# A change to a kernel

A Trainium2 kernel in raw Bass. Each change is traced through the code before it is run; then its result is given, and at the end why.

## The inputs

From the reference program:

~~~python
kernel_name = 'mk_decoder_postln_d1_seqx_r4_445c36'
~~~

The reference program's inputs, by name, type and shape:

~~~text
x: float32 [4, 512, 512]
ctx_1024: float32 [4, 512, 256]
L0_attn_log_decay: float32 [16]
L0_attn_Wq: float32 [512, 512]
L0_attn_Wk: float32 [512, 512]
L0_attn_Wv: float32 [512, 512]
L0_attn_Wo: float32 [512, 512]
L0_attn_Wg1: float32 [512, 32]
L0_attn_Wg2: float32 [32, 512]
L0_attn_norm_w: float32 [512]
L0_xattn_Wq: float32 [128, 256]
L0_xattn_bq: float32 [128]
L0_xattn_Wk: float32 [128, 256]
L0_xattn_bk: float32 [128]
L0_ffn_gate_w: float32 [512, 1536]
L0_ffn_up_w: float32 [512, 1536]
L0_ffn_down_w: float32 [1536, 512]
L0_ffn_gate_scale: float32 [1536]
L0_ffn_up_scale: float32 [1536]
L0_ffn_down_scale: float32 [512]
~~~

## The kernel

This version passes the check below. Parts that the changes do not touch are left out, as marked.

~~~python
from contextlib import ExitStack
import concourse.bass as bass
from concourse import mybir
F32 = mybir.dt.float32
F32R = mybir.dt.float32r
F16 = mybir.dt.float16
BF16 = mybir.dt.bfloat16
U32 = mybir.dt.uint32
I32 = mybir.dt.int32
ALU = mybir.AluOpType
ACT = mybir.ActivationFunctionType
AX_X = mybir.AxisListType.X
P = 128
B, N, D = 4, 512, 512
H, HD = 16, 32
C = N // P
K = D // P
G = K
J = P // HD
CTX = 256
KC = CTX // P
FF = 1536
FT = FF // P
# ... lines 24 to 27 left out
PA_USES = C + C + 2 * G
B5_USES = 1 + 3 * G
# ... lines 30 to 35 stand in the diff
          gate_w, up_w, down_w, gate_s, up_s, down_s, out):
    x_t = x.rearrange("b (t p) d -> (b t) p d", p=P)
# ... lines 38 to 43 left out
    with ExitStack() as top:
        def sem(name):
            return top.enter_context(nc.semaphore(name))
        def sb(name, shape, dt=F32, stack=top):
            return stack.enter_context(nc.sbuf_tensor(name, shape, dt))
        bank = [top.enter_context(nc.psum_tensor(f"bank{i}", [P, 512], F32)) for i in range(8)]
        ident = sb("ident", [P, P])
        wgu = sb("wgu", [P, 2, K, FF], F16)
        wdn = sb("wdn", [P, FT, D], BF16)
# ... lines 53 to 57 left out
        with ExitStack() as ph:
# ... lines 59 to 115 left out
            wv_loaded, wo_loaded = sem("wv_loaded"), sem("wo_loaded")
            FIRST, REST = slice(0, P), slice(P, D)
            small_loaded = sem("small_loaded")
            g1raw_loaded, g2raw_loaded, ldb_loaded, ldp_loaded = (
                sem("g1raw_loaded"), sem("g2raw_loaded"), sem("ldb_loaded"), sem("ldp_loaded"))
            const_done, iota_done, tables_done, masks_exp = (
                sem("const_done"), sem("iota_done"), sem("tables_done"), sem("masks_exp"))
            masks_done, ramps_done, wo_scaled = sem("masks_done"), sem("ramps_done"), sem("wo_scaled")
            wqk_loaded = {(w, i): sem(f"{w}_{i}_loaded") for w in ("wq", "wk") for i in ("first", "rest")}
# ... lines 125 to 130 stand in the diff
            raw_loaded = [sem(f"raw{i}_loaded") for i in range(2)]
            magic_exp, magic_ready, raw_added, prep_done = (
                sem("magic_exp"), sem("magic_ready"), sem("raw_added"), sem("prep_done"))
            pa_ps, xt_done, xth_done, qkv_done = sem("pa_ps"), sem("xt_done"), sem("xth_done"), sem("qkv_done")
            b5_ps, b5_done, g1h_done = sem("b5_ps"), sem("b5_done"), sem("g1h_done")
            qd_ready = sem("qd_ready")
            sc_ps, probs_done, pv_done, og_done = sem("sc_ps"), sem("probs_done"), sem("pv_done"), sem("og_done")
            state_step, sq_ready, ss_ps, ss_done = sem("state_step"), sem("sq_ready"), sem("ss_ps"), sem("ss_done")
            rs_ready, rs_wide_done, bc_ps, bc_done = sem("rs_ready"), sem("rs_wide_done"), sem("bc_ps"), sem("bc_done")
            oth_done, ot_done, wo_ps, y_done = sem("oth_done"), sem("ot_done"), sem("wo_ps"), sem("y_done")
# ... lines 141 to 155 left out
            SC_BANK = (2, 3, 6, 7)
# ... lines 157 to 167 left out
            def heads(b, nb):
                st = []
                for g in range(G):
# ... lines 171 to 183 stand in the diff
                        st.append(("prep", b, (2, 5)[g // 2]))
                    st.append(("k",) + later)
                    if g >= 1:
                        st.append(("heads_back", b, g - 1))
                    for c in range(C):
# ... lines 189 to 193 left out
                        if c == 1 and g >= 1:
                            st.append(("ot", b, g - 1))
                    st += [("gated", b, g), ("k_turned",) + later, ("prep", b, (1, 3, 4, 6)[g])]
                return st
# ... lines 198 to 211 stand in the diff
                weights = st.index(("k", b, g)) + 1
# ... lines 213 to 227 stand in the diff
                    stage(*st)
                with eng.Fori(0, B - 1) as i:
# ... lines 230 to 254 left out
        with ExitStack() as ph:
            def s2(name, shape, dt=F32):
                return sb(name, shape, dt, ph)
# ... lines 258 to 263 left out
            tanh_scale, fuse_scale, back = s2("tanh_scale", [P, FT]), s2("fuse_scale", [P, FT]), s2("back", [P, FT])
            sc = s2("sc", [P, 6, FT])
            norms = s2("norms", [P, 2 * FT])
            ct_hi, ct_lo = s2("ct_hi", [P, KC, N], F32R), s2("ct_lo", [P, KC, N], F32R)
            qk_hi, qk_lo = s2("qk_hi", [P, 2, N], F32R), s2("qk_lo", [P, 2, N], F32R)
            x1n = s2("x1n", [P, C, D])
# ... lines 270 to 276 stand in the diff
            x1t_hi, x1t_lo = s2("x1t_hi", [P, K, N], F32R), s2("x1t_lo", [P, K, N], F32R)
            x2n = s2("x2n", [P, C, D])
            x2k = s2("x2k", [P, C, D])
            x2t_hi, x2t_lo = s2("x2t_hi", [P, K, N], F16), s2("x2t_lo", [P, K, N], F16)
            fu_hi, fu_lo = s2("fu_hi", [P, FT, N], F16), s2("fu_lo", [P, FT, N], F16)
            th, tu, fu = s2("th", [P, 2, N]), s2("tu", [P, 2, N]), s2("fu", [P, 2, N])
            y3 = s2("y3", [P, C, D])
            down_b = s2("down_b", [P, D])
            xw_loaded, cn_loaded = sem("xw_loaded"), sem("cn_loaded")
            sc_loaded, xb_loaded, down_loaded = sem("sc_loaded"), sem("xb_loaded"), sem("down_loaded")
            x1_loaded = [sem(f"x1n{t}_loaded") for t in range(C)]
# ... lines 288 to 295 stand in the diff
            mv2_ready, ve2_ready, rstd2_ready = sem("mv2_ready"), sem("ve2_ready"), sem("rstd2_ready")
            x2_ready, x2k_ready = sem("x2_ready"), sem("x2k_ready")
            g_ps, u_ps, th_done, tu_done, gu_done = sem("g_ps"), sem("u_ps"), sem("th_done"), sem("tu_done"), sem("gu_done")
            fhi_done, flo_done, dn_ps, dn_done = sem("fhi_done"), sem("flo_done"), sem("dn_ps"), sem("dn_done")
# ... lines 300 to 306 stand in the diff
                i, f4, k = n // (3 * K), n // K % 3, n % K
                dst = (fu_hi, fu_lo)[n // FT][:, n % FT, :].bitcast(BF16)
                return dst, wgu[:, i, k, f4 * 512:(f4 + 1) * 512]
# ... lines 310 to 326 left out
                return XP_USES * b + n + 1
            def xp_read(b, n):
# ... lines 329 to 335 stand in the diff
                for f in range(FT + C):
                    if fi is not None:
                        if f < FT:
# ... lines 339 to 403 left out
            def gpsimd_phase2(pool):
# ... lines 405 to 411 left out
                def x_stage(b, st):
# ... lines 413 to 418 left out
                    elif st[0] == "squares":
                        pool.wait_ge(og_done, 1 + B * G)
                        dst, w = sq_piece(st[1])
# ... lines 422 to 427 left out
                def inner_tile(i, f):
                    if 1 <= f <= C:
                        t = f - 1
                        pool.wait_ge(x2_ready, i * C + t + 1)
                        nc.gpsimd.tensor_tensor(x2k[:, t, :], x2n[:, t, :], one[:].to_broadcast([P, D]), ALU.mult
                                                ).then_inc(x2k_ready, 1)
                    pool.wait_ge(fhi_done, i * FT + f + 1)
                    nc.gpsimd.tensor_tensor(fu_lo[:, f, :], fu[:, f % 2, :], fu_hi[:, f, :], ALU.subtract
# ... lines 436 to 441 stand in the diff
                        rstd_op(mv3, ve3, rstd3, t, mv3_ready, ve3_ready, rstd3_ready, n)
                def tail(i):
                    rstd_op(mv3, ve3, rstd3, C - 1, mv3_ready, ve3_ready, rstd3_ready, (i + 1) * C)
                return x_stage, inner_tile, down_tile, tail
            def scalar_phase2(act):
                def high(b, n, dst, src, **kw):
                    act.wait_ge(xp_ps, xp_result(b, n))
                    nc.scalar.activation(dst, src, **kw).then_inc(xhi_done, 1)
                def blocks(b, n):
                    return xp(b, n)[:].rearrange("p (k c) -> p k c", k=K)
                def x_stage(b, st):
                    if st[0] == "weights":
                        act.wait_ge(xw_ps, 1)
                        for i in range(2):
                            nc.scalar.activation(xw_hi[:, i, :, :],
                                                 bank[0][:, i * CTX:(i + 1) * CTX].rearrange("p (k c) -> p k c", k=KC),
                                                 ACT.Copy, scale=(-1.0, 1.0)[i]).then_inc(xwh_done, 1)
# ... lines 459 to 472 stand in the diff
                    elif st[0] == "qk":
                        for i in range(2):
                            high(b, QK + i, qk_hi[:, i, :], xp(b, QK + i)[:], func=ACT.Identity, bias=xb[:, i:i + 1])
# ... lines 476 to 507 left out
            def tensor_phase2(pe):
                def column_norms():
                    pe.wait_ge(const2, 3)
                    pe.wait_ge(og_done, 1 + B * G)
# ... lines 512 to 521 stand in the diff
                            mm = nc.tensor.matmul(bank[4][:, col:col + 1], sq_piece(n)[0][:, f * P:(f + 1) * P],
                                                  ones[:], start=True, stop=True)
                    mm.then_inc(norms_done, 1)
                def three(out_, a_hi, a_lo, b_hi, b_lo, ks):
                    for k in ks:
                        for q, (a, bb) in enumerate(((a_hi, b_hi), (a_hi, b_lo), (a_lo, b_hi))):
                            mm = nc.tensor.matmul(out_, a(k), bb(k), start=(k == 0 and q == 0),
# ... lines 529 to 594 left out
                def inner_tile(i, f):
                    if f == 0:
                        pe.wait_ge(xp_done, xp_read(i, X2T + C - 1))
                    pe.wait_ge(gu_done, i * FT + f + 1)
                    for w, (first_bank, ready) in enumerate(((0, g_ps), (2, u_ps))):
                        for k in range(K):
                            for q, xt in enumerate((x2t_hi, x2t_lo)):
                                mm = nc.tensor.matmul(bank[first_bank + f % 2][:], wgu[:, w, k, f * P:(f + 1) * P],
                                                      xt[:, k, :], start=(k + q == 0), stop=(k == K - 1 and q == 1))
                        mm.then_inc(ready, 1)
                def down_tile(i, t):
                    if t == 0:
# ... lines 607 to 619 stand in the diff
                def small(ins):
                    step[0] += 1
# ... lines 622 to 633 left out
                def finish_scales():
                    dve.wait_ge(sqrt_done, 1)
                    small(nc.vector.tensor_scalar(sc[:, 4, :], sc[:, 2, :], D * 1.1, None, ALU.mult))
# ... lines 637 to 649 stand in the diff
                        ins = nc.vector.tensor_tensor(dst, src, hi, ALU.subtract)
                    elif bias is None:
                        ins = nc.vector.scalar_tensor_tensor(out=dst, in0=src, scalar=scale, in1=hi, op0=ALU.mult,
# ... lines 653 to 663 left out
                def x_stage(b, st):
                    if st[0] == "weights":
# ... lines 666 to 671 left out
                        for i in range(2):
                            src = bank[0][:, i * CTX:(i + 1) * CTX].rearrange("p (k c) -> p k c", k=KC)
# ... lines 674 to 677 left out
                        dve.drain().then_inc(xw_done, 2)
                        dve.wait_ge(sc_loaded, 32)
                        nc.vector.tensor_scalar(tanh_scale[:], gs[:], 0.5 / X2_SCALE, None, ALU.mult
                                                ).then_inc(scales_done, 1)
                    elif st[0] == "norms":
# ... lines 683 to 694 stand in the diff
                    elif st[0] == "qk":
                        for i in range(2):
# ... lines 697 to 701 left out
                    elif st[0] == "en":
                        for m in st[1:]:
# ... lines 704 to 709 stand in the diff
                            dve.wait_ge(einv_ready, b * C + m + 1)
                            nc.vector.tensor_scalar(att[:, m, :], att[:, m, :], einv[:, m:m + 1], None, ALU.mult
# ... lines 712 to 736 left out
                def inner_tile(i, f):
                    n = i * FT + f + 1
                    dve.wait_ge(th_done, n)
                    nc.vector.scalar_tensor_tensor(out=tu[:, f % 2, :], in0=th[:, f % 2, :], scalar=1.0,
                                                   in1=bank[f % 2][:], op0=ALU.add, op1=ALU.mult).then_inc(tu_done, 1)
                    dve.wait_ge(tu_done, n)
                    dve.wait_ge(u_ps, n)
                    dve.wait_ge(flo_done, n)
# ... lines 745 to 750 stand in the diff
                                            ALU.subtract, ALU.mult).then_inc(out_ready, 1)
                def stats3(i, t):
                    n = i * C + t + 1
                    dve.wait_ge(y3_ready, n)
                    nc.vector.bn_stats(bst3[:], y3[:, t, :])
                    dve.drain()
                    nc.vector.bn_aggr(mv3[:, t, :], bst3[:]).then_inc(mv3_ready, 1)
# ... lines 758 to 773 stand in the diff
        with nc.Block() as block:
            @block.sync
            def _(sp):
                def load_x(b, t):
                    sp.wait_ge(x1_stored[t], 16 * b)
                    sp.dma_start(xy[:, t, :], x_t[b * C + t]).then_inc(x_loaded[t], 16)
                def load_y(b, t):
# ... lines 781 to 789 stand in the diff
                                  ).then_inc(wqk_loaded[w, "rest"], 16)
                sp.dma_start(nw_p[:], nw.rearrange("(k p) -> p k", p=P), allow_slow_non_contiguous=True
# ... lines 792 to 796 left out
                sp.dma_start(wo_raw, wo.rearrange("(k p) n -> p k n", p=P)).then_inc(wo_loaded, 16)
                def load_raw(b, r):
                    n = b * PREP + r
                    if r < 6:
                        src = (gate_t, up_t)[r // 3][b, :, (r % 3) * 512:(r % 3 + 1) * 512]
                    else:
                        src = down_t[b * 3 + (r - 6)]
                    sp.wait_ge(prep_done, n + 1 if r == 0 else n)
                    sp.dma_start(raw[:, r % 2, :], src).then_inc(raw_loaded[r % 2], 16)
                def store_x1(b, c):
                    sp.wait_ge(x1_ready, b * C + c + 1)
                    sp.dma_start(x1_dram[b * C + c], xy[:, c, :]).then_inc(x1_stored[c], 16)
                def stage(name, b, *a):
                    if name == "x":
                        t = a[0]
                        sp.wait_ge(pa_ps, pa_result(b, t))
# ... lines 813 to 823 stand in the diff
                            load_raw(b + 1, 1)
                    elif name == "scores" and a[0] == 1:
                        if not isinstance(b, int):
                            for t in range(C):
                                load_x(b + 1, t)
                        else:
# ... lines 830 to 839 stand in the diff
                def set_up(part):
                    if part == 0:
# ... lines 842 to 850 left out
                        pool.sem_inc(prep_done, 1)
# ... lines 852 to 858 stand in the diff
                    elif part == 4:
# ... lines 860 to 865 left out
                    elif part == 5:
                        pool.wait_ge(wg_hi_done, 3)
# ... lines 868 to 878 stand in the diff
                        return
                    if name == "wo":
                        for k in range(K):
                            pool.wait_ge(wvo_hi_done, K + k + 1)
                            nc.gpsimd.tensor_tensor(w_lo["wo"][:, k, :], wo_raw[:, k, :], f32v(w_hi["wo"][:, k, :]),
                                                    ALU.subtract).then_inc(wlo_done, 1)
                    elif name == "prep":
                        r = a[0]
                        pool.wait_ge(magic_ready, b * PREP + r + 1)
                        piece = raw[:, r % 2, :]
                        nc.gpsimd.tensor_tensor(piece, piece, magic[:, r % 2, :], ALU.add).then_inc(raw_added, 1)
                        pool.wait_ge(raw_added, b * PREP + r + 1)
                        if r < 6:
                            dst = wgu[:, r // 3, b, (r % 3) * 512:(r % 3 + 1) * 512]
# ... lines 893 to 895 left out
                    elif name == "q_decay":
                        g = a[0]
                        m = b * G + g
                        if g == 1:
                            pool.wait_ge(og_done, 1 + b * G)
# ... lines 901 to 905 left out
                        nc.gpsimd.tensor_tensor(
                            qd[:, g % 2, :, :], qf[:, g % 2, P:N].rearrange("p (c s) -> p c s", c=C - 1),
                            qdec[:, g, :].unsqueeze(1).to_broadcast([P, C - 1, P]), ALU.mult).then_inc(qd_ready, 1)
                    elif name == "ss":
# ... lines 910 to 916 stand in the diff
                        nc.gpsimd.tensor_tensor(var_e[:, c:c + 1], mv[:, c, 1:2], eps_tile[:], ALU.add
# ... lines 918 to 922 left out
            @block.scalar
# ... lines 924 to 929 stand in the diff
                            act.dma_start(ldp[j * HD:(j + 1) * HD, :],
                                         ld.rearrange("(g j) -> j g", j=J)[j:j + 1, :].to_broadcast([HD, G]),
                                         allow_slow_non_contiguous=True).then_inc(ldp_loaded, 16)
                    elif part == 3:
                        act.wait_ge(ramps_done, 3)
                        act.wait_ge(ldp_loaded, 16 * J)
                        nc.scalar.activation(kdec_t[:], ldb[:], ACT.Exp, scale=ramp_p[:, 0:1])
                        for g in range(G):
# ... lines 938 to 943 stand in the diff
                        return
                    if name == "masks":
# ... lines 946 to 1016 left out
            def _(pe):
# ... lines 1018 to 1036 left out
                def stage(name, b, *a):
# ... lines 1038 to 1051 left out
                    elif name in ("q", "k"):
# ... lines 1053 to 1060 left out
                        for k in range(K):
                            for i, (wt, xt) in enumerate(((w_hi, xt_hi), (w_hi, xt_lo), (w_lo, xt_hi))):
                                mm = nc.tensor.matmul(bank[n % 2][:], wt["w" + name][:, k, g * P:(g + 1) * P],
                                                      xt[:, k, :], start=(k + i == 0), stop=(k == K - 1 and i == 2))
                        mm.then_inc(pa_ps, 1)
                    elif name == "v":
                        t = a[0]
                        n = V0 + t
# ... lines 1069 to 1082 stand in the diff
                                mm = nc.tensor.matmul(bank[5][:], wt[:, k, :], xt[:, k, :],
                                                      start=(k + i == 0), stop=(k == K - 1 and i == 1))
                        mm.then_inc(b5_ps, 1)
                    elif name == "scores":
# ... lines 1087 to 1090 left out
                        if g == 0:
                            pe.wait_ge(y_done, 1 + C * b)
                        for c in range(C):
                            ch = slice(c * P, (c + 1) * P)
                            for j in range(J):
                                r = slice(j * HD, (j + 1) * HD)
                                mm = nc.tensor.matmul(bank[SC_BANK[j]][:, ch], kf[r, ch], qf[r, g % 2, ch],
# ... lines 1098 to 1131 left out
                    elif name == "ss":
                        g = a[0]
                        pe.wait_ge(sq_ready, b * G + g + 1)
                        for c in range(C):
                            mm = nc.tensor.matmul(bank[4][:, c * J:(c + 1) * J], osq[:, c, :], head_rows[:],
                                                  start=True, stop=True)
                        mm.then_inc(ss_ps, 1)
                    elif name == "heads_back":
                        g = a[0]
                        pe.wait_ge(rs_wide_done, b * G + g + 1)
                        if g < G - 1:
                            pe.wait_ge(b5_done, b5_read(b, b5_use("state", g + 1)))
                        elif isinstance(b, int) and b == B - 1:
                            pe.wait_ge(b5_done, b5_read(b, b5_use("gate", g)))
                        else:
                            pe.wait_ge(b5_done, b5_read(b + 1, b5_use("g1", 0)))
                        for c in range(C):
                            mm = nc.tensor.transpose(bank[5][:, c * P:(c + 1) * P], rs_wide[:, c, :], ident[:])
                        mm.then_inc(bc_ps, 1)
# ... lines 1151 to 1157 stand in the diff
                        if c >= 2:
                            pe.wait_ge(y_done, 1 + b * C + c - 1)
                        for k in range(K):
                            if c == 0 and k == K - 1:
                                pe.wait_ge(ot_done, b * G + G)
                            for i, (ot, wt) in enumerate(((ot_hi, w_hi), (ot_hi, w_lo), (ot_lo, w_hi))):
                                mm = nc.tensor.matmul(bank[6 + c % 2][:], ot[:, k, c * P:(c + 1) * P], wt["wo"][:, k, :],
                                                      start=(k + i == 0), stop=(k == K - 1 and i == 2))
                        mm.then_inc(wo_ps, 1)
                run(pe, stage, *tensor_phase2(pe))
            @block.vector
            def _(dve):
# ... lines 1170 to 1175 left out
                def set_up(part):
                    if part == 0:
# ... lines 1178 to 1183 left out
                        for t in range(C):
                            dve.sem_inc(x1_stored[t], 16)
# ... lines 1186 to 1193 left out
                    elif part == 1:
                        in_two_parts(1, "wq", wq_raw, "first", FIRST)
# ... lines 1196 to 1204 stand in the diff
                    elif part == 5:
                        dve.wait_ge(g1raw_loaded, 64)
# ... lines 1207 to 1217 left out
                def x1(b, c):
                    dve.wait_ge(rstd_ready, b * C + c + 1)
                    nc.vector.tensor_scalar(xy[:, c, :], xy[:, c, :], mv[:, c, 0:1], rstd[:, c:c + 1],
                                            ALU.subtract, ALU.mult).then_inc(x1_ready, 1)
                def stage(name, b, *a):
# ... lines 1223 to 1235 left out
                    elif name == "x":
# ... lines 1237 to 1239 left out
                        nc.vector.tensor_tensor(xt_lo[sl], bank[x_bank(b, t)][:].rearrange("p (k c) -> p k c", k=K),
                                                f32v(xt_hi[sl]), ALU.subtract).then_inc(xt_done, 1)
                    elif name == "g1":
                        dve.wait_ge(g1h_done, b + 1)
                        q = slice(HD, 2 * HD)
# ... lines 1245 to 1251 stand in the diff
                        g = a[0]
                        dve.wait_ge(sc_ps, b * G + g + 1)
# ... lines 1254 to 1258 left out
                    elif name == "state":
                        g = a[0]
                        m = b * G + g
                        dve.wait_ge(b5_ps, b5_result(b, b5_use("state", g)))
# ... lines 1263 to 1268 left out
                        for c in range(1, C - 1):
                            dve.wait_ge(state_step, 2 * m + c)
                            nc.vector.scalar_tensor_tensor(
                                out=state[:, c, :], in0=state[:, c - 1, :], scalar=qdec[:, g, P - 1:P],
                                in1=state[:, c, :], op0=ALU.mult, op1=ALU.add
                                ).then_inc((state_step, b5_done)[c // (C - 2)], 1)
# ... lines 1275 to 1281 stand in the diff
                                                       scalar=1.0, in1=bank[4][:], op0=ALU.add, op1=ALU.mult
                                                       ).then_inc(og_done, 1)
# ... lines 1284 to 1298 left out
                    elif name == "out":
                        c = a[0]
                        n = b * C + c + 1
                        dve.wait_ge(wo_ps, 1 + n)
# ... lines 1303 to 1316 stand in the diff
        'L0_xattn_bk', 'L0_ffn_gate_w', 'L0_ffn_up_w', 'L0_ffn_down_w', 'L0_ffn_gate_scale',
        'L0_ffn_up_scale', 'L0_ffn_down_scale']
def kernel(**inputs):
# ... lines 1320 to 1325 left out
    for name in _INS:
        a = _np.ascontiguousarray(inputs[name])
        arrays[f"in_{name}_dram"] = a
        args.append(nc.dram_tensor(f"in_{name}_dram", a.shape, _mybir.dt.from_np(a.dtype), kind="ExternalInput").ap())
    args.append(nc.dram_tensor("out_0_dram", (B, N, D), _mybir.dt.float32, kind="ExternalOutput").ap())
# ... lines 1331 to 1333 left out
~~~

## The check

Each version is built for the chip and then run in the instruction-level simulator with its race detector on. The run must end, and the outputs must be finite and agree with the reference within bounds. A version can fail by a data race, a semaphore race, a deadlock, NaN or inf, wrong values, a read of memory that it has not written, or a refusal by the build. The simulator fills memory that was never written with NaN and refuses most reads of bytes that still belong to an earlier tile.

## Change 1, to the kernel above

~~~diff
--- before.py
+++ after.py
@@ -30,6 +30,7 @@
 XP_USES = 24
 PREP = 9
 QKV_USES = C + 2 * G
+V_LO = K // 2
 def f32v(ap):
     return ap.bitcast(F32)
 def build(nc, x, ctx_in, ld, wq, wk, wv, wo, wg1, wg2, nw, xwq, xbq, xwk, xbk,
@@ -125,6 +126,7 @@
             wqk_hi_done, wqk_lo_done, wvo_hi_done, wg_hi_done, wlo_done = (
                 sem("wqk_hi_done"), sem("wqk_lo_done"), sem("wvo_hi_done"), sem("wg_hi_done"), sem("wlo_done"))
             ident_zero, head_rows_step, wg1_zero = sem("ident_zero"), sem("head_rows_step"), sem("wg1_zero")
+            wv_lo_done = sem("wv_lo_done")
             x_loaded = [sem(f"x{t}_loaded") for t in range(C)]
             y_loaded = [sem(f"y{t}_loaded") for t in range(C)]
             x1_stored = [sem(f"x1_{t}_stored") for t in range(C)]
@@ -171,13 +173,15 @@
                     later = (b, g + 1) if g < G - 1 else (nb, 0)
                     scores = [("scores", b, g), ("probs", b, g)]
                     if g == G - 1 and nb is None:
-                        return st + scores
+                        return st
                     q = [("q",) + later]
                     if g == 0:
                         st += q + scores
                     else:
                         st += scores + [("ss", b, g - 1)] + q
                     st += [("q_decay",) + later, ("state", b, g)]
+                    if g == 0:
+                        st.append(("prep", b, 0))
                     if g >= 1:
                         st.append(("wide", b, g - 1))
                     if g in (1, 3):
@@ -198,14 +202,15 @@
             def outputs_and_values(b, nb):
                 g = G - 1
                 return [("v", nb, 0), ("ss", b, g), ("g1", nb), ("wide", b, g), ("v", nb, 1), ("prep", b, 7),
-                        ("v", nb, 2), ("heads_back", b, g), ("ot", b, g), ("v", nb, 3), ("out", b, 0), ("prep", b, 8),
-                        ("out", b, 1), ("out", b, 2), ("prep", nb, 0), ("out", b, 3), ("end", b)]
+                        ("v", nb, 2), ("heads_back", b, g), ("ot", b, g), ("v", nb, 3), ("out", b, 0), ("stats", b, 0), ("prep", b, 8),
+                        ("out", b, 1), ("stats", b, 1), ("norm", b, 0), ("out", b, 2), ("stats", b, 2), ("norm", b, 1),
+                        ("out", b, 3), ("stats", b, 3), ("norm", b, 2), ("norm", b, 3)]
             def first_batch_start():
-                return [("setup", 0, 0), ("masks", 0, 0), ("masks", 0, 1), ("x", 0, 0), ("x", 0, 1), ("setup", 0, 1),
-                        ("x", 0, 2), ("x", 0, 3), ("setup", 0, 2), ("masks", 0, 2), ("masks", 0, 3), ("setup", 0, 3),
-                        ("q", 0, 0), ("k", 0, 0), ("setup", 0, 4),
-                        ("v", 0, 0), ("v", 0, 1), ("setup", 0, 5), ("q_decay", 0, 0), ("v", 0, 2), ("prep", 0, 0),
-                        ("v", 0, 3), ("k_turned", 0, 0), ("g1", 0), ("wo", 0), ("tables", 0)]
+                return [("setup", 0, 0), ("masks", 0, 0), ("masks", 0, 1), ("x", 0, 0), ("x", 0, 1), ("x", 0, 2),
+                        ("x", 0, 3), ("setup", 0, 1), ("setup", 0, 2), ("masks", 0, 2), ("masks", 0, 3), ("setup", 0, 3),
+                        ("q", 0, 0), ("k", 0, 0), ("setup", 0, 4), ("v", 0, 0), ("v", 0, 1), ("setup", 0, 5),
+                        ("k_turned", 0, 0), ("q_decay", 0, 0), ("v", 0, 2), ("v", 0, 3), ("g1", 0), ("wo", 0),
+                        ("tables", 0)]
             def last_batch():
                 b, g = B - 1, G - 1
                 st = heads(b, None)
@@ -213,15 +218,18 @@
                 ctx = st.index(("values", b, g - 1, 2))
                 return [("X", "first loads")] + st[:weights] + [("X", "loads"), ("X", "weights")] + st[weights:ctx] + [
                     ("X", "ctx")] + st[ctx:] + [
-                    ("ss", b, g - 1), ("X", "qk"), ("state", b, g), ("prep", b, 5), ("wide", b, g - 1), ("X", "en", 0, 1),
-                    ("heads_back", b, g - 1), ("values", b, g, 0), ("values", b, g, 1), ("ot", b, g - 1),
-                    ("values", b, g, 2), ("gate", b, g), ("values", b, g, 3), ("gated", b, g),
-                    ("X", "x1t", 0, 1), ("ss", b, g), ("X", "en", 2, 3), ("prep", b, 6), ("wide", b, g),
-                    ("X", "x1t", 2, 3), ("prep", b, 7), ("X", "at", 0, 1), ("heads_back", b, g), ("ot", b, g),
+                    ("X", "qk"), ("ss", b, g - 1), ("scores", b, g), ("probs", b, g), ("state", b, g), ("prep", b, 5),
+                    ("wide", b, g - 1), ("X", "en", 0, 1), ("heads_back", b, g - 1), ("values", b, g, 0),
+                    ("values", b, g, 1), ("X", "soft", 0, 1), ("ot", b, g - 1), ("values", b, g, 2), ("gate", b, g),
+                    ("values", b, g, 3), ("prep", b, 6), ("gated", b, g),
+                    ("X", "x1t", 0, 1), ("ss", b, g), ("X", "en", 2, 3), ("X", "soft", 2, 3), ("wide", b, g),
+                    ("prep", b, 7), ("X", "x1t", 2, 3), ("heads_back", b, g), ("ot", b, g), ("X", "at", 0, 1),
                     ("X", "at", 2, 3), ("prep", b, 8),
-                    ("out", b, 0), ("X", "squares", 0), ("X", "xm", 0), ("out", b, 1), ("X", "squares", 1), ("X", "xm", 1),
-                    ("X", "squares", 2), ("X", "xm", 2), ("X", "squares", 3), ("X", "xm", 3), ("out", b, 2),
-                    ("X", "x2t", 0, 1), ("out", b, 3), ("X", "x2t", 2, 3), ("X", "norms"), ("end", b),
+                    ("out", b, 0), ("stats", b, 0), ("X", "squares", 0), ("X", "xm", 0),
+                    ("out", b, 1), ("stats", b, 1), ("norm", b, 0), ("X", "squares", 1), ("X", "xm", 1),
+                    ("X", "squares", 2), ("X", "xm", 2), ("X", "squares", 3), ("X", "xm", 3),
+                    ("out", b, 2), ("stats", b, 2), ("norm", b, 1), ("X", "x2t", 0, 1),
+                    ("out", b, 3), ("X", "x2t", 2, 3), ("stats", b, 3), ("norm", b, 2), ("X", "norms"), ("norm", b, 3),
                     ("X", "scales")]
             def run(eng, stage, x_stage, inner_tile, down_tile, tail=None):
                 for st in first_batch_start():
@@ -270,7 +278,7 @@
             att = s2("att", [P, C, N])
             att_hi, att_lo = s2("att_hi", [P, K, N], F32R), s2("att_lo", [P, K, N], F32R)
             nmax, esum, einv = s2("nmax", [P, C]), s2("esum", [P, C]), s2("einv", [P, C])
-            bst2, bst3 = s2("bst2", [P, 6]), s2("bst3", [P, 6])
+            bst2, bst3, bst4 = s2("bst2", [P, 6]), s2("bst3", [P, 6]), s2("bst4", [P, 2, 6])
             mv2, mv3 = s2("mv2", [P, C, 2]), s2("mv3", [P, C, 2])
             ve2, ve3 = s2("ve2", [P, C]), s2("ve3", [P, C])
             rstd2, rstd3 = s2("rstd2", [P, C]), s2("rstd3", [P, C])
@@ -288,8 +296,7 @@
             out_stored = [sem(f"out{t}_stored") for t in range(C)]
             xw_ps, xwh_done, xw_done = sem("xw_ps"), sem("xwh_done"), sem("xw_done")
             const2, norms_done = sem("const2"), sem("norms_done")
-            sq_pool, sq_act, sq_dve = sem("sq_pool"), sem("sq_act"), sem("sq_dve")
-            back_done = sem("back_done")
+            sq_pool, sq_act = sem("sq_pool"), sem("sq_act")
             sc_step, sqrt_done, scales_done, wdn_done = sem("sc_step"), sem("sqrt_done"), sem("scales_done"), sem("wdn_done")
             xp_ps, xp_done, xhi_done, exp_done = sem("xp_ps"), sem("xp_done"), sem("xhi_done"), sem("exp_done")
             nmax_ready, einv_ready = sem("nmax_ready"), sem("einv_ready")
@@ -300,7 +307,7 @@
             y3_ready, mv3_ready, ve3_ready = sem("y3_ready"), sem("mv3_ready"), sem("ve3_ready")
             rstd3_ready, out_ready = sem("rstd3_ready"), sem("out_ready")
             SQ = 2 * 3 * K
-            SQ_ACT, SQ_DVE = 4, 18
+            SQ_ACT = 4
             def share(first, end, quarter):
                 return [first + (end - first) * (quarter + i) // 4 for i in range(2)]
             def sq_piece(n):
@@ -329,7 +336,11 @@
                 return 2 + XP_USES * b + n + 1
             def xhi(b, n):
                 return len(HIGHS) * b + HIGHS.index(n) + 1
-            X_STAGES = [[], [("ctx",)], [("qk",)], [("en", 0, 1)], [("x1t", 0, 1)], [("en", 2, 3)], [("x1t", 2, 3)],
+            HALVES = (slice(0, D // 2), slice(D // 2, D))
+            def last_tile(i, t):
+                return isinstance(i, int) and i == B - 1 and t == C - 1
+            X_STAGES = [[("ctx",)], [], [("qk",)], [("en", 0, 1), ("soft", 0, 1)], [("x1t", 0, 1)],
+                        [("en", 2, 3), ("soft", 2, 3)], [("x1t", 2, 3)],
                         [("at", 0, 1)], [("at", 2, 3)], [("xm", 0)], [("xm", 1)], [("xm", 2), ("xm", 3)],
                         [("x2t", 0, 1)], [("x2t", 2, 3)], [], []]
             def schedule(x_stage, inner_tile, down_tile, fi, xb_):
@@ -436,6 +447,8 @@
                                             ).then_inc(flo_done, 1)
                 def down_tile(i, t):
                     n = i * C + t + 1
+                    if last_tile(i, t):
+                        return
                     pool.wait_ge(dn_done, 2 + n)
                     nc.gpsimd.tensor_tensor(y3[:, t, :], y3[:, t, :], x2k[:, t, :], ALU.add).then_inc(y3_ready, 1)
                     if t < C - 1:
@@ -459,14 +472,9 @@
                     elif st[0] == "squares":
                         act.wait_ge(og_done, 1 + B * G)
                         act.wait_ge(prep_done, 1 + B * PREP)
-                        for n in range(*share(SQ_ACT, SQ_DVE, st[1])):
+                        for n in range(*share(SQ_ACT, SQ, st[1])):
                             dst, w = sq_piece(n)
                             nc.scalar.activation(dst, w, ACT.Square).then_inc(sq_act, 1)
-                    elif st[0] == "scales":
-                        act.wait_ge(back_done, 1)
-                        for f in range(0, FT, 2):
-                            nc.scalar.activation(wdn[:, f, :], wdn[:, f, :], ACT.Identity, scale=back[:, f:f + 1]
-                                                 ).then_inc(wdn_done, 1)
                     elif st[0] == "ctx":
                         for k in range(KC):
                             high(b, CT + k, ct_hi[:, k, :], xp(b, CT + k)[:], func=ACT.Copy)
@@ -512,10 +520,8 @@
                     for n in range(SQ):
                         if n < SQ_ACT:
                             pe.wait_ge(sq_pool, n + 1)
-                        elif n < SQ_DVE:
+                        else:
                             pe.wait_ge(sq_act, n - SQ_ACT + 1)
-                        else:
-                            pe.wait_ge(sq_dve, n - SQ_DVE + 1)
                         i, f4, k = n // (3 * K), n // K % 3, n % K
                         for f in range(4):
                             col = (k * 2 + i) * FT + f4 * 4 + f
@@ -607,13 +613,15 @@
                         pe.wait_ge(flo_done, 2 + i * FT + FT - 2)
                         pe.wait_ge(wdn_done, FT)
                     pe.wait_ge(dn_done, i * C + t + 1)
-                    for f in range(FT):
-                        if t == 0 and f >= FT - 2:
-                            pe.wait_ge(flo_done, 2 + i * FT + f + 1)
-                        for q, fa in enumerate((fu_hi, fu_lo)):
-                            mm = nc.tensor.matmul(bank[4 + t % 2][:], fa[:, f, t * P:(t + 1) * P], wdn[:, f, :],
-                                                  start=(f + q == 0), stop=(f == FT - 1 and q == 1))
-                    mm.then_inc(dn_ps, 1)
+                    for h, cols in enumerate(HALVES if last_tile(i, t) else (slice(0, D),)):
+                        for f in range(FT):
+                            if t == 0 and f >= FT - 2:
+                                pe.wait_ge(flo_done, 2 + i * FT + f + 1)
+                            for q, fa in enumerate((fu_hi, fu_lo)):
+                                mm = nc.tensor.matmul(bank[4 + t % 2 + h][:, cols], fa[:, f, t * P:(t + 1) * P],
+                                                      wdn[:, f, cols], start=(f + q == 0),
+                                                      stop=(f == FT - 1 and q == 1))
+                        mm.then_inc(dn_ps, 1)
                 return x_stage, inner_tile, down_tile
             def vector_phase2(dve):
                 step = [0]
@@ -637,13 +645,9 @@
                     small(nc.vector.tensor_scalar(sc[:, 5, :].bitcast(U32), sc[:, 4, :].bitcast(U32), 0x7F800000, None,
                                                   ALU.bitwise_and))
                     small(nc.vector.tensor_scalar(back[:], sc[:, 5, :], 2.0 / FUSE_TOP, None, ALU.mult))
-                    dve.sem_inc(back_done, 1)
                     small(nc.vector.reciprocal(sc[:, 0, :], back[:]))
                     small(nc.vector.tensor_scalar(sc[:, 1, :], sc[:, 3, :], 0.5 / X2_SCALE ** 2, None, ALU.mult))
                     nc.vector.tensor_tensor(fuse_scale[:], sc[:, 0, :], sc[:, 1, :], ALU.mult).then_inc(scales_done, 1)
-                    for f in range(1, FT, 2):
-                        nc.vector.tensor_scalar(wdn[:, f, :], wdn[:, f, :], back[:, f:f + 1], None, ALU.mult
-                                                ).then_inc(wdn_done, 1)
                 def low(b, n, dst, hi, src, scale=None, bias=None):
                     dve.wait_ge(xhi_done, xhi(b, n))
                     if scale is None and bias is None:
@@ -683,12 +687,6 @@
                         bound_squared()
                     elif st[0] == "scales":
                         finish_scales()
-                    elif st[0] == "squares":
-                        dve.wait_ge(og_done, 1 + B * G)
-                        dve.wait_ge(prep_done, 1 + B * PREP)
-                        for n in range(*share(SQ_DVE, SQ, st[1])):
-                            dst, w = sq_piece(n)
-                            nc.vector.tensor_tensor(dst, w, w, ALU.mult).then_inc(sq_dve, 1)
                     elif st[0] == "ctx":
                         for k in range(KC):
                             low(b, CT + k, ct_lo[:, k, :], f32v(ct_hi[:, k, :]), xp(b, CT + k)[:])
@@ -704,6 +702,7 @@
                             dve.wait_ge(xp_ps, xp_result(b, en_use(m)))
                             nc.vector.tensor_reduce(nmax[:, m:m + 1], xp(b, en_use(m))[:], AX_X, ALU.min
                                                     ).then_inc(nmax_ready, 1)
+                    elif st[0] == "soft":
                         for m in st[1:]:
                             dve.wait_ge(exp_done, b * C + m + 1)
                             nc.vector.reciprocal(einv[:, m:m + 1], esum[:, m:m + 1]).then_inc(einv_ready, 1)
@@ -745,6 +744,9 @@
                     nc.vector.scalar_tensor_tensor(out=fu[:, f % 2, :], in0=bank[2 + f % 2][:],
                                                    scalar=fuse_scale[:, f:f + 1], in1=tu[:, f % 2, :],
                                                    op0=ALU.mult, op1=ALU.mult).then_inc(gu_done, 1)
+                    if i == 0:
+                        nc.vector.tensor_scalar(wdn[:, f, :], wdn[:, f, :], back[:, f:f + 1], None, ALU.mult
+                                                ).then_inc(wdn_done, 1)
                 def norm3(i, t):
                     dve.wait_ge(rstd3_ready, i * C + t + 1)
                     nc.vector.tensor_scalar(y3[:, t, :], y3[:, t, :], mv3[:, t, 0:1], rstd3[:, t:t + 1],
@@ -758,16 +760,36 @@
                 def down_tile(i, t):
                     n = i * C + t + 1
                     dve.wait_ge(down_loaded, 16)
+                    dve.wait_ge(out_stored[t], 16 * (i + 1))
+                    if last_tile(i, t):
+                        dve.wait_ge(x2k_ready, n)
+                        for h, cols in enumerate(HALVES):
+                            dve.wait_ge(dn_ps, n + h)
+                            nc.vector.tensor_tensor(y3[:, t, cols], bank[4 + t % 2 + h][:, cols], down_b[:, cols], ALU.mult
+                                                    ).then_inc(dn_done, 1)
+                            dve.wait_ge(dn_done, 2 + n + h)
+                            nc.vector.tensor_tensor(y3[:, t, cols], y3[:, t, cols], x2k[:, t, cols], ALU.add
+                                                    ).then_inc(y3_ready, 1)
+                            dve.wait_ge(y3_ready, n + h)
+                            nc.vector.bn_stats(bst4[:, h, :], y3[:, t, cols])
+                        dve.drain()
+                        nc.vector.bn_aggr(mv3[:, t, :], bst4[:]).then_inc(mv3_ready, 1)
+                        return
                     dve.wait_ge(dn_ps, n)
-                    dve.wait_ge(out_stored[t], 16 * (i + 1))
                     nc.vector.tensor_tensor(y3[:, t, :], bank[4 + t % 2][:], down_b[:], ALU.mult
                                             ).then_inc(dn_done, 1)
+                    if i == B - 1:
+                        stats3(i, t)
+                        if t >= 1:
+                            norm3(i, t - 1)
+                        return
                     if t >= 1:
                         stats3(i, t - 1)
                     if t >= 2:
                         norm3(i, t - 2)
                 def tail(i):
-                    stats3(i, C - 1)
+                    if i < B - 1:
+                        stats3(i, C - 1)
                     norm3(i, C - 2)
                     norm3(i, C - 1)
                 return x_stage, inner_tile, down_tile, tail
@@ -781,9 +803,7 @@
                     sp.dma_start(xy[:, t, :], x_t[b * C + t]).then_inc(y_loaded[t], 16)
                 for t in range(C):
                     sp.dma_start(xy[:, t, :], x_t[t]).then_inc(x_loaded[t], 16)
-                for w, dst, src in (("wq", wq_raw, wq), ("wk", wk_raw, wk)):
-                    sp.dma_start(dst[:, :, FIRST], src.rearrange("(k p) n -> p k n", p=P)[:, :, FIRST]
-                                  ).then_inc(wqk_loaded[w, "first"], 16)
+                sp.wait_ge(wqk_loaded["wk", "first"], 16)
                 sp.dma_start(wv_raw, wv.rearrange("(k p) n -> p k n", p=P)).then_inc(wv_loaded, 16)
                 for w, dst, src in (("wq", wq_raw, wq), ("wk", wk_raw, wk)):
                     sp.dma_start(dst[:, :, REST], src.rearrange("(k p) n -> p k n", p=P)[:, :, REST]
@@ -813,11 +833,12 @@
                         if not isinstance(b, int):
                             load_y(b - 1, t)
                     elif name == "setup" and a[0] == 5:
-                        sp.wait_ge(wlo_done, K + 2)
+                        sp.wait_ge(wlo_done, V_LO + 2)
                         load_raw(b, 0)
                         load_raw(b, 1)
+                        load_raw(b, 2)
                     elif name == "prep":
-                        if a[0] + 2 < PREP:
+                        if 1 <= a[0] < PREP - 2:
                             load_raw(b, a[0] + 2)
                         elif a[0] == PREP - 1 and not isinstance(b, int):
                             load_raw(b + 1, 0)
@@ -830,10 +851,10 @@
                             for t in range(C):
                                 sp.wait_ge(x1_stored[t], 16 * B)
                                 load_y(b, t)
-                    elif name == "out" and a[0] >= 1:
-                        store_x1(b, a[0] - 1)
-                    elif name == "end":
-                        store_x1(b, C - 1)
+                    elif name == "norm":
+                        store_x1(b, a[0])
+                        if a[0] == C - 1 and not isinstance(b, int):
+                            load_raw(b + 1, 2)
                 run_loads(sp, stage, *sync_phase2(sp))
             @block.gpsimd
             def _(pool):
@@ -852,7 +873,7 @@
                         nc.gpsimd.memset(neg_half[:], -0.5)
                         nc.gpsimd.memset(eps_tile[:], EPS)
                     elif part == 3:
-                        for k in range(K):
+                        for k in range(1, K, 2):
                             pool.wait_ge(wvo_hi_done, k + 1)
                             nc.gpsimd.tensor_tensor(w_lo["wv"][:, k, :], wv_raw[:, k, :], f32v(w_hi["wv"][:, k, :]),
                                                     ALU.subtract).then_inc(wlo_done, 1)
@@ -868,11 +889,11 @@
                         q = slice(3 * HD, 4 * HD)
                         nc.gpsimd.tensor_tensor(wg1_a[:, :, q], g1raw[:, :, q], f32v(wg1_a[:, :, q]), ALU.subtract
                                                 ).then_inc(wlo_done, 1)
-                        pool.wait_ge(wlo_done, K + 1)
+                        pool.wait_ge(wlo_done, V_LO + 1)
                         q = slice(2 * HD, 3 * HD)
                         nc.gpsimd.tensor_tensor(wg2_st[q, :], g2raw[q, :], f32v(wg2_st[q, :]), ALU.subtract
                                                 ).then_inc(wlo_done, 1)
-                        pool.wait_ge(wlo_done, K + 2)
+                        pool.wait_ge(wlo_done, V_LO + 2)
                 def stage(name, b, *a):
                     if name == "setup":
                         set_up(a[0])
@@ -910,7 +931,7 @@
                         g = a[0]
                         pool.wait_ge(ss_done, 1 + b * G + g + 1)
                         nc.gpsimd.tensor_tensor(rs[:, g, :], ss_e[:, g, :], neg_half[:], ALU.pow).then_inc(rs_ready, 1)
-                    elif name == "out":
+                    elif name == "stats":
                         c = a[0]
                         n = b * C + c + 1
                         pool.wait_ge(mv_ready, n)
@@ -924,6 +945,9 @@
             def _(act):
                 def set_up(part):
                     if part == 0:
+                        for w, dst, src in (("wq", wq_raw, wq), ("wk", wk_raw, wk)):
+                            act.dma_start(dst[:, :, FIRST], src.rearrange("(k p) n -> p k n", p=P)[:, :, FIRST]
+                                          ).then_inc(wqk_loaded[w, "first"], 16)
                         act.dma_start(ldb[:], ld.rearrange("(a h) -> a h", a=1).to_broadcast([P, H])
                                       ).then_inc(ldb_loaded, 16)
                         for j in range(J):
@@ -938,6 +962,9 @@
                             mm = nc.scalar.activation(qdec[:, g, :], ramp, ACT.Exp, scale=ldp[:, g:g + 1],
                                                       bias=ldp[:, g:g + 1])
                         mm.then_inc(tables_done, 1)
+                        act.wait_ge(wv_loaded, 16)
+                        for k in range(K):
+                            nc.scalar.activation(w_hi["wv"][:, k, :], wv_raw[:, k, :], ACT.Copy).then_inc(wvo_hi_done, 1)
                 def stage(name, b, *a):
                     if name == "setup":
                         set_up(a[0])
@@ -1069,14 +1096,14 @@
                         pe.wait_ge(qkv_done, qkv_read(b, n - 2))
                         for k in range(K):
                             if first_batch and t == 0:
-                                pe.wait_ge(wlo_done, k + 1)
+                                pe.wait_ge((wv_lo_done, wlo_done)[k % 2], k // 2 + 1)
                             for i, (xt, wt) in enumerate(((xt_hi, w_hi), (xt_hi, w_lo), (xt_lo, w_hi))):
                                 mm = nc.tensor.matmul(bank[n % 2][:], xt[:, k, t * P:(t + 1) * P], wt["wv"][:, k, :],
                                                       start=(k + i == 0), stop=(k == K - 1 and i == 2))
                         mm.then_inc(pa_ps, 1)
                     elif name == "g1":
                         if first_batch:
-                            pe.wait_ge(wlo_done, K + 2)
+                            pe.wait_ge(wlo_done, V_LO + 2)
                         pe.wait_ge(b5_done, b5_free(b, b5_use("g1", 0)))
                         for k in range(K):
                             for i, (wt, xt) in enumerate(((wg1_a, xt_hi), (wg1_b, xt_lo))):
@@ -1151,7 +1178,7 @@
                     elif name == "out":
                         c = a[0]
                         if first_batch or not isinstance(b, int):
-                            pe.wait_ge(wlo_done, 2 * K + 2)
+                            pe.wait_ge(wlo_done, V_LO + 2 + K)
                         if c == 0:
                             pe.wait_ge(ot_done, b * G + G - 1)
                             pe.wait_ge(probs_done, 1 + J * G * (b + 1))
@@ -1196,9 +1223,10 @@
                     elif part == 2:
                         in_two_parts(2, "wk", wk_raw, "first", FIRST)
                     elif part == 3:
-                        dve.wait_ge(wv_loaded, 16)
-                        for k in range(K):
-                            nc.vector.tensor_copy(w_hi["wv"][:, k, :], wv_raw[:, k, :]).then_inc(wvo_hi_done, 1)
+                        for k in range(0, K, 2):
+                            dve.wait_ge(wvo_hi_done, k + 1)
+                            nc.vector.tensor_tensor(w_lo["wv"][:, k, :], wv_raw[:, k, :], f32v(w_hi["wv"][:, k, :]),
+                                                    ALU.subtract).then_inc(wv_lo_done, 1)
                         in_two_parts(3, "wq", wq_raw, "rest", REST)
                     elif part == 4:
                         in_two_parts(4, "wk", wk_raw, "rest", REST)
@@ -1245,7 +1273,7 @@
                         nc.vector.tensor_tensor(g1_st[q, :], bank[5][q, :], f32v(g1_st[q, :]), ALU.subtract
                                                 ).then_inc(b5_done, 1)
                     elif name == "tables":
-                        dve.wait_ge(wlo_done, K)
+                        dve.wait_ge(wlo_done, V_LO)
                         dve.wait_ge(masks_done, H)
                         dve.wait_ge(tables_done, 1)
                     elif name == "probs":
@@ -1275,7 +1303,7 @@
                     elif name == "gated":
                         g = a[0]
                         if g == 0:
-                            dve.wait_ge(wlo_done, 2 * K + 2)
+                            dve.wait_ge(wlo_done, V_LO + 2 + K)
                         dve.wait_ge(b5_done, b5_read(b, b5_use("gate", g)))
                         dve.wait_ge(pv_done, C * (b * G + g + 1))
                         nc.vector.scalar_tensor_tensor(out=og[:, g % 2, :], in0=gt[:],
@@ -1303,14 +1331,14 @@
                         dve.wait_ge(y_loaded[c], 16 * (b + 1))
                         nc.vector.tensor_tensor(xy[:, c, :], bank[6 + c % 2][:], xy[:, c, :], ALU.add
                                                 ).then_inc(y_done, 1)
-                        dve.wait_ge(y_done, 1 + n)
+                    elif name == "stats":
+                        c = a[0]
+                        dve.wait_ge(y_done, 1 + b * C + c + 1)
                         nc.vector.bn_stats(bst[:], xy[:, c, :])
                         dve.drain()
                         nc.vector.bn_aggr(mv[:, c, :], bst[:]).then_inc(mv_ready, 1)
-                        if c >= 1:
-                            x1(b, c - 1)
-                    elif name == "end":
-                        x1(b, C - 1)
+                    elif name == "norm":
+                        x1(b, a[0])
                 run(dve, stage, *vector_phase2(dve))
 _INS = ['x', 'ctx_1024', 'L0_attn_log_decay', 'L0_attn_Wq', 'L0_attn_Wk', 'L0_attn_Wv', 'L0_attn_Wo',
         'L0_attn_Wg1', 'L0_attn_Wg2', 'L0_attn_norm_w', 'L0_xattn_Wq', 'L0_xattn_bq', 'L0_xattn_Wk',
~~~

### Trace

1. The hunks in order:
 - Constant: `V_LO = 2`. New semaphore `wv_lo_done`.
 - Stage lists: prep 0 moves into `heads`; "end" becomes "stats"/"norm"; "soft" splits from "en"; the start and last batch are reordered.
 - `bst4` is added; `sq_dve` and `back_done` are removed; ACT squares cover 4..23.
 - `HALVES`, `last_tile` and `X_STAGES` are new or changed. The last down tile is split over banks 5 and 6, with pool skipped.
 - `wdn` scaling moves to DVE `inner_tile` when `i == 0`.
 - SP/ACT: the first wq/wk loads move to ACT, with an SP wait before wv. `load_raw` is rescheduled.
 - wv: high part on ACT, low part split between DVE and pool. The `wlo_done` thresholds are rewritten.

2. wv. ACT waits `wv_loaded` 16 and increments `wvo_hi_done` 1..4. DVE handles k=0,2 with waits 1 and 3, giving `wv_lo_done` 1,2. Pool handles k=1,3 with waits 2 and 4, giving `wlo_done` 1,2. PE waits `(wv_lo_done, wlo_done)[k % 2]` at `k // 2 + 1`: 1,1,2,2. Each wait covers its own k, high part included. Part 5 takes `wlo_done` to 3 and 4, matching `V_LO + 1` and `V_LO + 2`. Wo takes it to 8 = `V_LO + 2 + K`, and every printed wait is at most 8.

3. Can the setup waits form a ring? SP waits for `wqk_loaded["wk","first"]`, issued by ACT in part 0 before any ACT wait in the printed lines. ACT part 3 needs ramps, ldp and wv. DVE part 3 needs ACT part 3. Nothing printed in ACT's path needs DVE part 3, so no cycle appears.

4. Raw slots. At setup 5 SP issues loads 0 and 1 (`prep_done` >= 1, seeded by pool), then load 2 at `prep_done` >= 2, meaning prep 0 is finished and slot 0 is free. SP is parked until prep 0, which now follows state g=0. The intermediate stages need no SP load: the next x loads come at scores g=1. Later loads: prep 1 gives 3, through prep 6 giving 8. In the loop, prep 8 issues (b+1,0) with threshold 9(b+1)+1 and (b+1,1) with 9(b+1)+1. `("norm", b, 3)` issues (b+1,2) with 9(b+1)+2, met by prep 0 of the next batch, after all four stores are issued. Per-slot load order is unchanged.

5. Prep sequence. `heads` gives 0,1 / 2,3 / 4 with its end prep 4: g=1 gives 2 then 3, g=2 gives 4, g=3 gives 5 then 6, and 7,8 follow. In the last batch `heads` returns early and the list supplies 5,6,7,8. Each appears once and in order.

6. LayerNorm split. "out" leaves `y_done` at 1+n; "stats" waits for that value, then bn_stats, drain, bn_aggr. Pool's rstd moves to "stats". Norm c follows stats c in both lists. Another DVE instruction, the "out" add, always sits between one bn_aggr and the next write of `bst`, and "stats" waits for its `y_done` before that write. SP stores at "norm" after `x1_ready`.

7. Last-batch X order: qk, en 01, soft 01, x1t 01, en 23, soft 23, x1t 23, at, xm, x2t. The xp uses keep their relative order. Soft waits for `exp_done`, and ACT's exp needs only the `nmax_ready` from en. Scores g=3 now follow ss g=2 on every engine, so PE, DVE and pool agree.

8. Squares. `share(4, 24, q)` gives 4..8, 9..13, 14..18, 19..23: twenty increments. PE's last wait is 24-1-4+1 = 20. DVE lost its waits on `og_done` and `prep_done`. Is DVE's later `wdn` write ordered after prep 8? ACT squares wait `prep_done` 1+B*PREP, PE norms wait `sq_act`, and `norms_done` follows. DVE's norms work reads bank 4, but its own wait is left out. Even without it, `inner_tile` waits `th_done`, `u_ps` and `flo_done`; PE produces `u_ps` after its norms stage, so prep 8 is behind that wait.
 Could an xm write on DVE overlap memory prep still reads, since phase-two tensors are allocated after phase one's stack closes? The layout lines are left out; this stays unproved.

9. `wdn`. DVE f=0..11 in batch 0 gives `wdn_done` 12 = FT, and PE waits for FT at t=0. `back` was finished by `small` earlier. The test `i == 0` needs a Python integer for the first batch; the phase-two driver is left out. The same goes for `i == B - 1` and `i < B - 1`.

10. Down tiles, i=3. Tiles n=13,14,15: DVE multiplies, pool adds, then `stats3(i, t)`, and norms 0 and 1 at t=1,2. For n=16, PE waits `dn_done` >= 16, so tile 14 has left bank 5. Half 0 goes to bank 5 columns 0:256, half 1 to bank 6 columns 256:512, `dn_ps` 16 and 17. Is bank 6 still in xp use? PE's `inner_tile` at f=0 waited `xp_read(i, X2T + C - 1)`, and no batch follows, which closes it. The Trainium skill's page PSUM says a first matmul clears bits over its own bank only, so the other half is untouched.

11. DVE, last tile: `dn_done` goes 17 to 18, wait 18; `y3_ready` 15 (already waited in stats3 for t=2) to 16, wait 16. Half 1 gives 19 and 17, waits 19 and 17. `x2k_ready` 16 comes from pool at f=4. Both `bst4` rows are written before drain and bn_aggr, and `mv3_ready` becomes 16. Pool's tail waits 16, DVE's tail does norms 2 and 3, so four norms are made. The VectorE instructions take one PSUM input each.

12. Space and layout. `bst4` is 48 bytes per partition, but it shifts later phase-two tensors over phase-one memory. The offsets cannot be formed from the printed lines.

13. Weighing: every printed count closes. The riskiest new access is the bank 6 write of the last half tile, closed by `pe.wait_ge(xp_done, xp_read(i, X2T + C - 1))`. Left over are memory overlap between phases with DVE's waits removed (a data race if it bites) and the bare tests on `i`. Neither is shown to fail, so a pass is forecast.

Verdict before the run: it passes the check (chance of passing: 66 in 100).

### Result

The version passed the check. It also gave the right result on a Trainium2 chip.

## Why change 1 passed

A near version failed with a data race:

~~~text
PsumBankConflict: PSUM bank conflict (core 0): DVE READ(bank5) and the earlier PE WRITE(bank5) both use PSUM bank 5, partitions 0-31, and nothing orders them: the earlier instruction is PE instruction #3596 and engine DVE is only synchronized with PE instructions through #3572.
Prior Instruction I-4064 :  PE Matmult out=[dt.float32@bank5_set+256:[[512, 128], [1, 256]]] in=[dt.bfloat16@wdn_set+5888:[[6144, 128], [1, 256]], dt.float16@fu_lo_set+6016:[[6144, 128], [1, 128]]] start_tensor_calc=False stop_tensor_calc=True tile_size=(128, 128) tile_position=(0, 0)  update:S[dn_ps]++1
[cut]
~~~

From that version to this one:

~~~diff
--- before.py
+++ after.py
@@ -614,10 +614,10 @@
                         pe.wait_ge(wdn_done, FT)
                     pe.wait_ge(dn_done, i * C + t + 1)
-                    for cols in HALVES if last_tile(i, t) else (slice(0, D),):
+                    for h, cols in enumerate(HALVES if last_tile(i, t) else (slice(0, D),)):
                         for f in range(FT):
                             if t == 0 and f >= FT - 2:
                                 pe.wait_ge(flo_done, 2 + i * FT + f + 1)
                             for q, fa in enumerate((fu_hi, fu_lo)):
-                                mm = nc.tensor.matmul(bank[4 + t % 2][:, cols], fa[:, f, t * P:(t + 1) * P],
+                                mm = nc.tensor.matmul(bank[4 + t % 2 + h][:, cols], fa[:, f, t * P:(t + 1) * P],
                                                       wdn[:, f, cols], start=(f + q == 0),
                                                       stop=(f == FT - 1 and q == 1))
@@ -766,5 +766,5 @@
                         for h, cols in enumerate(HALVES):
                             dve.wait_ge(dn_ps, n + h)
-                            nc.vector.tensor_tensor(y3[:, t, cols], bank[4 + t % 2][:, cols], down_b[:, cols], ALU.mult
+                            nc.vector.tensor_tensor(y3[:, t, cols], bank[4 + t % 2 + h][:, cols], down_b[:, cols], ALU.mult
                                                     ).then_inc(dn_done, 1)
                             dve.wait_ge(dn_done, 2 + n + h)
@@ -837,6 +837,7 @@
                         load_raw(b, 0)
                         load_raw(b, 1)
+                        load_raw(b, 2)
                     elif name == "prep":
-                        if a[0] + 2 < PREP:
+                        if 1 <= a[0] < PREP - 2:
                             load_raw(b, a[0] + 2)
                         elif a[0] == PREP - 1 and not isinstance(b, int):
@@ -853,4 +854,6 @@
                     elif name == "norm":
                         store_x1(b, a[0])
+                        if a[0] == C - 1 and not isinstance(b, int):
+                            load_raw(b + 1, 2)
                 run_loads(sp, stage, *sync_phase2(sp))
             @block.gpsimd
~~~

The easiest place to break is the last down tile, i=3, t=3, where the PE may run ahead of DVE. It waits once, `pe.wait_ge(dn_done, i * C + t + 1)` with 16, then writes both column halves. DVE waits `dn_ps` 16 and reads half 0 while the PE may be writing half 1.

`bank[4 + t % 2 + h][:, cols]`, on both engines, keeps them apart: half 0 uses bank 5, half 1 bank 6. DVE reads bank 6 only after `dn_ps` 17.

The near version used `bank[4 + t % 2][:, cols]` for both halves. Its message names PE #3596 writing bank 5 with a DVE read ordered only through #3572. The gap, 24, is FT × 2 = 12 × 2 matmuls: one half. Offset 5888 in `wdn` is 11 × 512 + 256, the last f of half 1. Disjoint columns do not help. The rule comes from the message and from the Trainium skill's PSUM page: two engines may not use one bank and quadrant at once, whatever the columns.

Earlier users of bank 6 as an xp bank are likely behind `pe.wait_ge(xp_done, xp_read(i, X2T + C - 1))`; the xp bank map is left out. The raw-load lines also differ between the versions but do not touch this bank.

The trace in hindsight. The forecast was right. Step 10 came nearest: it placed the halves in banks 5 and 6 and checked bank 6 against older users. It justified the separation by accumulation bits only, and never asked whether PE could write half 1 while DVE reads half 0, which is the fault the near version shows. Steps 8, 9 and 12 rested on left-out lines: what DVE's norms stage reads, the type of `i` in the driver, and the phase layout. The pass in the simulator shows no failure from these there, and the separate chip run gave the right result.

To carry over. When a PSUM tile is split into column halves so that DVE can drain one while the PE fills the other, check that the halves lie in different banks, since one wait before both halves orders nothing between the second write and the first read.
